# A change to a kernel

A Trainium2 kernel in Tile for eight cores. Each change is traced through the code before it is run; then its result is given, and at the end why.

## The inputs

From the reference program:

~~~python
kernel_name = 'mk_adaln_d1_jaxref_r4_85f897'
~~~

The reference program's inputs, by name, type and shape, before any split over the cores:

~~~text
L0_attn_x: bfloat16 [1, 2048, 1024]
L0_attn_Wq: bfloat16 [1024, 1024]
L0_attn_Wk: bfloat16 [1024, 256]
L0_attn_Wv: bfloat16 [1024, 256]
L0_attn_Wo: bfloat16 [1024, 1024]
L0_ffn_route_w: bfloat16 [8, 1024]
L0_ffn_A: bfloat16 [8, 16, 1024]
L0_ffn_Bw: bfloat16 [8, 1024, 16]
L0_c: bfloat16 [1, 1024]
L0_wmod: bfloat16 [1024, 6144]
~~~

## The kernel

This version passes the check below.

~~~python
from contextlib import ExitStack
import numpy as np
import concourse.bass as bass
from concourse import mybir
F32 = mybir.dt.float32
BF = mybir.dt.bfloat16
FP16 = mybir.dt.float16
U32 = mybir.dt.uint32
ACT = mybir.ActivationFunctionType
ALU = mybir.AluOpType
AX = mybir.AxisListType
ET = mybir.EngineType
PSUM = bass.MemoryType.PSUM
GROUPS = [list(range(8))]
MESH = ("core_a", "core_b", "hbm")
SCALE = 1.0 / float(np.sqrt(32.0))
STAND = 3.3 / (0.7978845608 * 32.0)
NC = 8
CT = 256
TK = 32
def input_shard_spec():
    return {
        "L0_attn_Wq": (None, MESH),
        "L0_attn_Wk": (None, MESH),
        "L0_attn_Wv": (None, MESH),
    }
def _tables():
    import ml_dtypes
    bf = ml_dtypes.bfloat16
    inv = (1.0 / 500000.0 ** (np.arange(0, 32, 2, dtype=np.float32) / 32)).astype(np.float32)
    fr = np.outer(np.arange(2048, dtype=np.float32), inv).astype(np.float32)
    c, s = np.cos(fr), np.sin(fr)
    cc = np.concatenate([c, c], 1).reshape(16, 128, 32).transpose(1, 0, 2)
    ss = np.concatenate([s, s], 1).reshape(16, 128, 32).transpose(1, 0, 2)
    rope = np.stack([cc, ss], 2).reshape(128, 16 * 2 * 32).astype(np.float16)
    eye = np.eye(128, dtype=np.float32)
    i = np.arange(128)
    pm = 0.25 * np.concatenate([i[:, None] // 4 == i[None, :] // 4, i[:, None] % 32 == i[None, :] % 32], 1)
    pm = np.ascontiguousarray(pm).astype(np.float32)
    cmask = np.where(i[None, :] <= i[:, None], 0.0, -3e38).astype(np.float32)
    iota = np.tile(np.arange(8, dtype=np.float32), (128, 1))
    f32c = np.ascontiguousarray(np.concatenate([eye, cmask, iota], 1)).astype(np.float32)
    dm = np.zeros((128, 4, 128), np.float32)
    for j in range(2):
        for t in range(64):
            dm[64 * j + t, 0, t] = 1.0
            dm[64 * j + t, 1, 64 + t] = 1.0
            dm[64 * j + t, 2, :t] = -1e30
            dm[64 * j + t, 3, :64 + t] = -1e30
    bfc = np.concatenate([dm.reshape(128, 512), eye], 1).astype(bf)
    return dict(rope=rope, pm=pm, f32c=f32c, bfc=bfc, eyeh=eye.astype(np.float16))
def kernel(tc, ins, outs):
    nc = tc.nc
    tb = {k: nc.inline_tensor(v, name="k_" + k) for k, v in _tables().items()}
    with ExitStack() as st:
        _body(tc, nc, ins, outs[0], tb, st)
def _after(tc, inst, dep):
    tc.add_manual_dep(inst.ins, dep.ins.name, mybir.DependencyInfo(
        mybir.DependencyClass.Sync, mybir.DependencyReason.DATA), reason="order")
def _body(tc, nc, ins, out, tb, st):
    x = ins["L0_attn_x"]
    cst = st.enter_context(tc.sbuf_pool(name="cst", bufs=1))
    big = st.enter_context(tc.sbuf_pool(name="big", bufs=1))
    wk = st.enter_context(tc.sbuf_pool(name="wk", bufs=3))
    ppool = st.enter_context(tc.sbuf_pool(name="pp", bufs=6))
    ps_s = st.enter_context(tc.tile_pool(name="ps_s", bufs=2, space=PSUM))
    ps_v = st.enter_context(tc.tile_pool(name="ps_v", bufs=1, space=PSUM))
    ps_m = st.enter_context(tc.tile_pool(name="ps_m", bufs=3, space=PSUM))
    def mm(shape, dt, name):
        return ps_m.tile(shape, dt, tag="mm", name=name)
    nc.scalar.preload_act_table_set("natural_log_exp_and_others")
    pid = nc.sync.partition_id()
    cb_ = cst.tile([128, 8], BF, name="c_in")
    nc.scalar.dma_start(out=cb_[:], in_=ins["L0_c"][0, :].rearrange("(p k) -> p k", k=8))
    wm = big.tile([128, 6, 8, 128], BF, name="wm")
    wmv = ins["L0_wmod"].rearrange("(p k) (m c) -> p k m c", k=8, m=6)
    def load_wm(m):
        return nc.sync.dma_start(out=wm[:, m], in_=wmv[:, :, m, bass.ds(pid * 128, 128)])
    xo = big.tile([128, NC, 256], BF, name="xo")
    xv = x[0].rearrange("(c s) (h d) -> h s c d", c=NC, h=4)
    xa = big.tile([128, NC, 256], BF, name="xa")
    xav = x[0].rearrange("(c r t) (h f) -> r (t h) c f", c=NC, r=8, h=4)
    nc.sync.dma_start(out=xa[:, 0, :], in_=xav[bass.ds(pid, 1), :, 0, :].rearrange("o p f -> (o p) f"))
    load_wm(1)
    load_wm(0)
    pmt = cst.tile([128, 2, 128], F32, name="pmt")
    nc.scalar.dma_start(out=pmt[:].rearrange("p a b -> p (a b)"), in_=tb["pm"][:, :])
    idh = cst.tile([128, 128], FP16, name="idh")
    nc.scalar.dma_start(out=idh[:], in_=tb["eyeh"][:, :])
    wqkv = big.tile([128, 8, 192], BF, name="wqkv")
    nc.scalar.dma_start(out=wqkv[:, :, 0:128], in_=ins["L0_attn_Wq"].rearrange("(k p) n -> p k n", p=128))
    nc.scalar.dma_start(out=wqkv[:, :, 128:160], in_=ins["L0_attn_Wk"].rearrange("(k p) n -> p k n", p=128))
    nc.sync.dma_start(out=wqkv[:, :, 160:192], in_=ins["L0_attn_Wv"].rearrange("(k p) n -> p k n", p=128))
    nc.sync.dma_start(out=xa[:, 1:NC, :], in_=xav[bass.ds(pid, 1), :, 1:NC, :].rearrange("o p c f -> (o p) c f"))
    rope = cst.tile([128, 16, 2, 32], FP16, name="rope")
    nc.sync.dma_start(out=rope[:].rearrange("p t a d -> p (t a d)"), in_=tb["rope"][:, :])
    fc = cst.tile([128, 264], F32, name="fc")
    nc.sync.dma_start(out=fc[:], in_=tb["f32c"][:, :])
    bfc = cst.tile([128, 640], BF, name="bfc")
    nc.sync.dma_start(out=bfc[:], in_=tb["bfc"][:, :])
    eyef, cmask, iota8 = fc[:, 0:128], fc[:, 128:256], fc[:, 256:264]
    dm = bfc[:, 0:512].rearrange("p (a b) -> p a b", a=4)
    idb = bfc[:, 512:640]
    wo = big.tile([128, 8, 1024], BF, name="wo")
    an = big.tile([128, 1024], BF, name="an")
    rn = big.tile([8, 1024], BF, name="rn")
    bwn = big.tile([128, 8, 8, 16], BF, name="bwn")
    def late_loads(dep):
        L = [load_wm(m) for m in (2, 4, 3, 5)]
        for h in range(4):
            L.append(nc.sync.dma_start(out=xo[32 * h:32 * h + 32, :, :], in_=xv[h, bass.ds(pid * TK, TK), :, :]))
        L.append(nc.sync.dma_start(out=an[:], in_=ins["L0_ffn_A"].rearrange("e r d -> (e r) d")))
        L.append(nc.sync.dma_start(out=rn[:], in_=ins["L0_ffn_route_w"][:, :]))
        L.append(nc.sync.dma_start(out=bwn[:], in_=ins["L0_ffn_Bw"].rearrange("e (j p) r -> p e j r", p=128)))
        L.append(nc.sync.dma_start(out=wo[:], in_=ins["L0_attn_Wo"].rearrange("(k p) n -> p k n", p=128)))
        _after(tc, L[0], dep)
    q4s = [big.tile([128, 2, 4, 64], FP16, name=f"q4_{c}") for c in range(NC)]
    k4s = [big.tile([128, 2, 2, 64], FP16, name=f"k4_{c}") for c in range(NC)]
    V = big.tile([128, 16, 33], BF, name="V")
    ones = cst.tile([128, 128], F32, name="ones")
    onesh = cst.tile([1, 128], FP16, name="onesh")
    half = cst.tile([128, 2], F32, name="half")
    Lst = cst.tile([128, NC, 8], F32, name="Lst")
    nc.gpsimd.memset(half[:, 0:1], -0.5)
    nc.gpsimd.memset(half[:, 1:2], 0.5)
    nc.gpsimd.memset(onesh[:], 1.0)
    nc.gpsimd.memset(V[:, :, 32:33], 1.0)
    nc.gpsimd.memset(ones[:], 1.0)
    def init_qk(c):
        nc.gpsimd.memset(q4s[c][:, :, :, 32:64], 0.0)
        nc.gpsimd.memset(k4s[c][:, :, :, 32:33], 1.0)
        nc.gpsimd.memset(k4s[c][:, :, :, 33:64], 0.0)
    for c in range(3):
        init_qk(c)
    scs = cst.tile([128, 8, 3], BF, name="scs")
    def silu_c():
        cf = cst.tile([128, 8], F32, name="cf")
        nc.vector.tensor_copy(cf[:], cb_[:])
        ce = cst.tile([128, 8], F32, name="ce")
        nc.scalar.activation(ce[:], cf[:], ACT.Exp, scale=-1.0)
        nc.vector.tensor_scalar(ce[:], ce[:], 1.0, None, op0=ALU.add)
        nc.vector.reciprocal(ce[:], ce[:])
        nc.vector.tensor_tensor(cf[:], cf[:], ce[:], op=ALU.mult)
        res = cst.tile([128, 8], F32, name="res")
        nc.vector.tensor_copy(scs[:, :, 0], cf[:])
        nc.vector.tensor_tensor(res[:], cf[:], scs[:, :, 0], op=ALU.subtract)
        nc.vector.tensor_copy(scs[:, :, 1], res[:])
        nc.vector.tensor_tensor(res[:], res[:], scs[:, :, 1], op=ALU.subtract)
        nc.vector.tensor_copy(scs[:, :, 2], res[:])
    def mods(ms, tag):
        n = len(ms)
        pm = mm([128, n, 3], F32, "pm" + tag)
        for i, m in enumerate(ms):
            for k in range(8):
                nc.tensor.matmul(pm[:, i, :], lhsT=wm[:, m, k, :], rhs=scs[:, k, :],
                                 start=(k == 0), stop=(k == 7))
        mod1 = cst.tile([128, n], F32, name="mod1" + tag)
        nc.vector.tensor_reduce(mod1[:], pm[:], axis=AX.X, op=ALU.add)
        mod = cst.tile([128, 8, n], F32, name="mod" + tag)
        with tc.collective(replica_groups=GROUPS, shared_outs=[mod[:]], sems=1, stream="m" + tag) as cc:
            (recv,) = cc.sems
            inc = cc.remote_dma_broadcast_einops(mod[:], mod1[:], remote_sem=recv, repeat="R p f -> S p R f")
            cc.wait_inc(recv, inc, acquire=[mod[:]])
        return {m: mod[:, :, i] for i, m in enumerate(ms)}
    def ln_stats(srcs, tag, w):
        n = len(srcs)
        st6 = wk.tile([128, n, 6], F32, tag="st6" + tag, name="st6" + tag)
        mv = wk.tile([128, 2, n], F32, tag="mv" + tag, name="mv" + tag)
        for i, src in enumerate(srcs):
            nc.vector.bn_stats(st6[:, i, :], src)
            nc.vector.bn_aggr(mv[:, :, i], st6[:, i, :])
        pl = mm([128, 2, n], F32, "pl")
        nc.tensor.matmul(pl[:].rearrange("p a n -> p (a n)"), lhsT=pmt[:, w, :], rhs=mv[:].rearrange("p a n -> p (a n)"),
                         start=True, stop=True)
        ms = wk.tile([128, 2, n], F32, tag="ms" + tag, name="ms" + tag)
        nc.vector.tensor_copy(ms[:], pl[:])
        return mv, ms
    def ln_var(mv, ms, tag, w):
        n = mv.shape[2]
        d = wk.tile([128, n], F32, tag="d" + tag, name="d" + tag)
        nc.vector.tensor_tensor(d[:], mv[:, 0, :], ms[:, 0, :], op=ALU.subtract)
        nc.vector.tensor_tensor(d[:], d[:], d[:], op=ALU.mult)
        pl2 = mm([128, n], F32, "pl2")
        nc.tensor.matmul(pl2[:], lhsT=pmt[:, w, :], rhs=d[:], start=True, stop=True)
        rs = wk.tile([128, n], F32, tag="rs" + tag, name="rs" + tag)
        nc.vector.scalar_tensor_tensor(rs[:], pl2[:], 1e-5, ms[:, 1, :], op0=ALU.add, op1=ALU.add)
        nc.gpsimd.tensor_tensor(rs[:], rs[:], half[:, 0:1].to_broadcast([128, n]), op=ALU.pow)
        return rs
    def xhat(src, ms, rs, i, tag):
        xh = wk.tile([128, 256], FP16, tag="xh" + tag, name="xh" + tag)
        nc.vector.tensor_scalar(xh[:], src, ms[:, 0, i:i + 1], rs[:, i:i + 1], op0=ALU.subtract, op1=ALU.mult)
        return xh
    def xh_transposed(xh, dst, order):
        pt = mm([128, 2, 128], FP16, "pth")
        for k in range(2):
            nc.tensor.transpose(pt[:, k, :], xh[:, k * 128:(k + 1) * 128], idh[:])
        nc.vector.tensor_copy(dst.rearrange("p (h k) t -> p k h t", h=4),
                              pt[:].rearrange("p k (%s) -> p k h t" % order, h=4))
    hTg = [big.tile([128, 8, 8, TK], FP16, name=f"hTg{c}") for c in range(NC)]
    def ln1(cs):
        t = "1" if len(cs) == 1 else "n"
        mv, ms = ln_stats([xa[:, c, :] for c in cs], t, 0)
        yield 1
        rs = ln_var(mv, ms, t, 0)
        yield 3
        for i, c in enumerate(cs):
            xh = xhat(xa[:, c, :], ms, rs, i, "1")
            yield 1
            hown = big.tile([128, 8, TK], FP16, name=f"hown{c}")
            xh_transposed(xh, hown[:], "t h")
            g = hTg[c]
            with tc.collective(replica_groups=GROUPS, shared_outs=[g[:]], sems=1, stream=f"h{c % 2}") as cc:
                (recv,) = cc.sems
                inc = cc.remote_dma_broadcast_einops(g[:], hown[:], remote_sem=recv, repeat="R p k t -> S p k R t")
                cc.wait_inc(recv, inc, acquire=[g[:]])
            yield 1
    P = {}
    def prep_post():
        M2 = mods((2, 4, 3, 5), "b")
        def gate(raw, name):
            sg = cst.tile([128, 8], F32, name=name + "_s")
            nc.vector.tensor_scalar(sg[:], raw, 0.0, 2.0, op0=ALU.is_ge, op1=ALU.mult)
            mg = cst.tile([128, 8], F32, name=name + "_m")
            nc.vector.tensor_scalar(mg[:], raw, -1.0, None, op0=ALU.mult)
            nc.vector.tensor_tensor(mg[:], mg[:], raw, op=ALU.max)
            nc.vector.tensor_scalar(mg[:], mg[:], 0.25, None, op0=ALU.max)
            nc.vector.tensor_scalar(sg[:], sg[:], -1.0, None, op0=ALU.add)
            nc.vector.tensor_tensor(mg[:], mg[:], sg[:], op=ALU.mult)
            return mg
        arr = big.tile([128, 8, 136], BF, name="arr")
        pa = mm([128, 8, 128], BF, "pa")
        for k in range(8):
            nc.tensor.transpose(pa[:, k, :], an[:, k * 128:(k + 1) * 128], idb)
        nc.vector.tensor_copy(arr[:, :, 0:128], pa[:])
        yield 1
        pr = mm([128, 8, 8], BF, "pr")
        for k in range(8):
            nc.tensor.transpose(pr[:, k, :], rn[:, k * 128:(k + 1) * 128], idb[0:8, 0:8])
        nc.vector.tensor_copy(arr[:, :, 128:136], pr[:])
        yield 2
        ga = gate(M2[2], "ga")
        gab = big.tile([128, 256], F32, name="gab")
        pg = mm([128, 256], F32, "pg")
        for h in range(4):
            dg = wk.tile([128, 2, 128], F32, tag="dg", name="dg")
            for k in range(2):
                nc.vector.tensor_scalar(dg[:, k, :], eyef, ga[:, h * 2 + k:h * 2 + k + 1], None, op0=ALU.mult)
            yield 1
            nc.tensor.matmul(pg[32 * h:32 * h + 32, :], lhsT=ones[:, 0:32], rhs=dg[:].rearrange("p a b -> p (a b)"),
                             start=True, stop=True, tile_position=(0, 32 * h), skip_group_check=True)
        nc.vector.tensor_copy(gab[:], pg[:])
        yield 1
        cb1 = cst.tile([128, 8], F32, name="cb1")
        nc.vector.tensor_scalar(cb1[:], M2[4], 1.0, None, op0=ALU.add)
        sbh = cst.tile([128, 8], FP16, name="sbh")
        nc.vector.tensor_copy(sbh[:], M2[3])
        ar = big.tile([128, 8, 144], FP16, name="ar")
        rf = wk.tile([128, 8, 8], F32, tag="rf", name="rf")
        nc.vector.tensor_tensor(rf[:], arr[:, :, 128:136], cb1[:].unsqueeze(2).to_broadcast([128, 8, 8]), op=ALU.mult)
        nc.vector.tensor_copy(ar[:, :, 128:136], rf[:])
        nc.vector.tensor_tensor(ar[:, :, 136:144], rf[:], ar[:, :, 128:136], op=ALU.subtract)
        for k in range(8):
            nc.vector.tensor_scalar(ar[:, k, 0:128], arr[:, k, 0:128], cb1[:, k:k + 1], None, op0=ALU.mult)
        yield 1
        pb_ = mm([1, 136], F32, "pbias")
        for k in range(8):
            nc.tensor.matmul(pb_[:], lhsT=sbh[:, k:k + 1], rhs=arr[:, k, :], start=(k == 0), stop=(k == 7))
        abf = cst.tile([1, 136], F32, name="abf")
        nc.vector.tensor_copy(abf[:], pb_[:])
        ab = cst.tile([1, 144], FP16, name="ab")
        nc.vector.tensor_copy(ab[:, 0:136], abf[:])
        nc.vector.tensor_tensor(ab[:, 136:144], abf[:, 128:136], ab[:, 128:136], op=ALU.subtract)
        yield 1
        gb = gate(M2[5], "gb")
        bwr = big.tile([128, 8, 8, 16], BF, name="bwr")
        for j in range(8):
            nc.vector.tensor_scalar(bwr[:, j], bwn[:, :, j, :], gb[:, j:j + 1], None, op0=ALU.mult)
        yield 2
        pb = mm([128, 8, 128], BF, "pb")
        for j in range(8):
            nc.tensor.transpose(pb[:, j, :], bwr[:, j].rearrange("p e r -> p (e r)"), idb)
        bwg = big.tile([128, 1024], BF, name="bwg")
        nc.vector.tensor_copy(bwg[:], pb[:].rearrange("p a b -> p (a b)"))
        P.update(gab=gab, ar=ar, ab=ab, bwg=bwg)
        yield 1
    kT = big.tile([128, 2048], FP16, name="kT")
    qT = big.tile([128, 2, 2048], FP16, name="qT")
    wf = big.tile([128, 8, 192], FP16, name="wf")
    wb = cst.tile([1, 192], FP16, name="wb")
    kap = cst.tile([128, 1], F32, name="kap")
    def fold_wqkv(M):
        ca1 = cst.tile([128, 8], F32, name="ca1")
        nc.vector.tensor_scalar(ca1[:], M[1], 1.0, None, op0=ALU.add)
        sah = cst.tile([128, 8], FP16, name="sah")
        nc.vector.tensor_copy(sah[:], M[0])
        for k in range(8):
            nc.vector.tensor_scalar(wf[:, k, :], wqkv[:, k, :], ca1[:, k:k + 1], None, op0=ALU.mult)
        pb = mm([1, 192], F32, "pbq")
        for k in range(8):
            nc.tensor.matmul(pb[:], lhsT=sah[:, k:k + 1], rhs=wqkv[:, k, :], start=(k == 0), stop=(k == 7))
        nc.vector.tensor_copy(wb[:], pb[:])
    def stand_scale():
        sq = cst.tile([128, 8, 32], F32, name="sq")
        nc.vector.tensor_tensor(sq[:], wf[:, :, 128:160], wf[:, :, 128:160], op=ALU.mult)
        s1 = cst.tile([128, 1], F32, name="s1")
        nc.vector.tensor_reduce(s1[:], sq[:].rearrange("p a b -> p (a b)"), axis=AX.X, op=ALU.add)
        pk = mm([128, 1], F32, "pkap")
        nc.tensor.matmul(pk[:], lhsT=ones[:], rhs=s1[:], start=True, stop=True)
        nc.vector.tensor_copy(kap[:], pk[:])
        nc.gpsimd.tensor_tensor(kap[:], kap[:], half[:, 1:2], op=ALU.pow)
        nc.vector.tensor_scalar(kap[:], kap[:], -STAND, None, op0=ALU.mult)
    def exact_block0():
        q4, k4 = q4s[0], k4s[0]
        pt = mm([128, 3, 128], FP16, "pt0")
        for p in range(2):
            nc.tensor.transpose(pt[:, p, :], q4[:, 0, 2 * p:2 * p + 2, :].rearrange("p h d -> p (h d)"), idh[:])
        nc.tensor.transpose(pt[:, 2, :], k4[:, 0].rearrange("p j d -> p (j d)"), idh[:])
        qk0 = wk.tile([128, 3, 128], FP16, tag="qk0", name="qk0")
        nc.vector.tensor_copy(qk0[:], pt[:])
        mx = wk.tile([128, 2, 2], F32, tag="mx", name="mx")
        pdd = [mm([128, 2, 128], F32, "s00") for j in range(2)]
        for p in range(2):
            for j in range(2):
                nc.tensor.matmul(pdd[j][:, p, :], lhsT=qk0[64 * j:64 * j + 32, p, :],
                                 rhs=qk0[64 * j:64 * j + 32, 2, :], start=True, stop=True,
                                 tile_position=(64 * j, 0))
        for j in range(2):
            sm = wk.tile([128, 2, 128], F32, tag="sm", name="sm")
            nc.vector.tensor_tensor(sm[:], pdd[j][:], cmask.unsqueeze(1).to_broadcast([128, 2, 128]), op=ALU.add)
            nc.vector.tensor_reduce(mx[:, :, j], sm[:], axis=AX.X, op=ALU.max)
        nc.vector.tensor_scalar(q4[:, 0, :, 32], mx[:].rearrange("p a j -> p (a j)"), -1.0, None, op0=ALU.mult)
    first_mm = []
    def qkv(c):
        q4, k4 = q4s[c], k4s[c]
        ps = mm([128, 2, 192], F32, "qkv")
        def rope_of(b0, n):
            bs = slice(b0, b0 + n)
            t0 = c * 2 + b0
            A = wk.tile([128, 2, 5, 32], FP16, tag="rA", name="rA")
            B = wk.tile([128, 2, 5, 32], FP16, tag="rB", name="rB")
            src = ps[:, bs, 0:160].rearrange("p b (h d) -> p b h d", d=32)
            nc.vector.tensor_tensor(A[:, bs], src, rope[:, t0:t0 + n, 0, :].unsqueeze(2).to_broadcast([128, n, 5, 32]), op=ALU.mult)
            nc.vector.tensor_tensor(B[:, bs], src, rope[:, t0:t0 + n, 1, :].unsqueeze(2).to_broadcast([128, n, 5, 32]), op=ALU.mult)
            nc.vector.tensor_tensor(q4[:, bs, :, 0:16], A[:, bs, 0:4, 0:16], B[:, bs, 0:4, 16:32], op=ALU.subtract)
            nc.vector.tensor_tensor(q4[:, bs, :, 16:32], A[:, bs, 0:4, 16:32], B[:, bs, 0:4, 0:16], op=ALU.add)
            def kb(t, lo):
                return t[:, bs, 4:5, lo:lo + 16].to_broadcast([128, n, 2, 16])
            nc.vector.tensor_tensor(k4[:, bs, :, 0:16], kb(A, 0), kb(B, 16), op=ALU.subtract)
            nc.vector.tensor_tensor(k4[:, bs, :, 16:32], kb(A, 16), kb(B, 0), op=ALU.add)
            nc.vector.tensor_copy(V[:, t0:t0 + n, 0:32], ps[:, bs, 160:192])
        def stand_of(b0, n):
            l1 = wk.tile([128, 2, 4], F32, tag="l1", name="l1")
            nc.vector.tensor_reduce(l1[:, b0:b0 + n], q4[:, b0:b0 + n, :, 0:32], axis=AX.X, op=ALU.add,
                                    apply_absolute_value=True)
            nc.vector.tensor_scalar(q4[:, b0:b0 + n, :, 32], l1[:, b0:b0 + n], kap[:, 0:1], None, op0=ALU.mult)
        for b in range(2):
            for k in range(8):
                i = nc.tensor.matmul(ps[:, b, :],
                                     lhsT=hTg[c][:, k, 4 * b:4 * b + 4, :].rearrange("p r t -> p (r t)"),
                                     rhs=wf[:, k, :], start=(k == 0), stop=False)
                if not first_mm:
                    first_mm.append(i)
                if k == 3:
                    yield 1
            nc.tensor.matmul(ps[:, b, :], lhsT=onesh[0:1, :], rhs=wb[:], start=False, stop=True)
            if c == 0:
                rope_of(b, 1)
                if b == 0:
                    exact_block0()
                else:
                    stand_of(1, 1)
            elif b == 1:
                rope_of(0, 2)
                stand_of(0, 2)
            yield 1
        yield 2
        pq = mm([128, 3, 256], FP16, "pq")
        for b in range(2):
            for p in range(2):
                nc.tensor.transpose(pq[:, p, b * 128:(b + 1) * 128],
                                    q4[:, b, 2 * p:2 * p + 2, :].rearrange("p h d -> p (h d)"), idh[:])
            nc.tensor.transpose(pq[:, 2, b * 128:(b + 1) * 128], k4[:, b].rearrange("p j d -> p (j d)"), idh[:])
        nc.vector.tensor_copy(kT[:, c * CT:(c + 1) * CT], pq[:, 2, :])
        nc.vector.tensor_copy(qT[:, :, c * CT:(c + 1) * CT], pq[:, 0:2, :])
        yield 1
    ctx = {}
    cgs = {}
    def emit_S(stp):
        c, kb = stp["k"]
        off = max(0, kb - 2 * c) * 128
        s = ps_s.tile([128, 2, 2, CT], F32, tag="s", name="s")
        diag = kb >= 2 * c
        for p in range(2):
            if diag:
                for t in range(2):
                    for j in range(2):
                        r = slice(64 * j, 64 * j + 64)
                        nc.tensor.matmul(s[:, j, p, off:off + 128], lhsT=dm[r, t, :], rhs=dm[r, 2 + t, :],
                                         start=(t == 0), stop=False, tile_position=(64 * j, 0),
                                         skip_group_check=True)
            for j in range(2):
                nc.tensor.matmul(s[:, j, p, off:], lhsT=kT[64 * j:64 * j + 33, kb * 128:(kb + 1) * 128],
                                 rhs=qT[64 * j:64 * j + 33, p, c * CT + off:(c + 1) * CT],
                                 start=not diag, stop=True, tile_position=(64 * j, 0),
                                 skip_group_check=True)
        Pt = ppool.tile([128, 2, 2, CT], BF, tag="P", name="P")
        nc.scalar.activation(Pt[:, :, :, off:], s[:, :, :, off:], ACT.Exp, scale=SCALE)
        stp["P"] = Pt
    def emit_PV(stp):
        c, kb = stp["k"]
        if kb == 0:
            ctx[c] = ps_v.tile([128, 2, 2, 2, 33], F32, tag="pv", name="pv")
        pv = ctx[c]
        Pt = stp["P"]
        for j in range(2):
            for p in range(2):
                for b in range(max(0, kb - 2 * c), 2):
                    nc.tensor.matmul(pv[:, j, p, b, :], lhsT=Pt[:, j, p, b * 128:(b + 1) * 128], rhs=V[:, kb, :],
                                     start=(kb == 0 and j == 0 and b == 0 and p == 0), stop=(kb == 2 * c + b),
                                     skip_group_check=True)
        if kb < 2 * c + 1:
            return
        ctxn = wk.tile([128, 2, 2, 2, 32], BF, tag="ctxn", name="ctxn")
        L = Lst[:, c, :].rearrange("p (j q b) -> p j q b", j=2, q=2)
        nc.vector.tensor_copy(L, pv[:, :, :, :, 32])
        rc = wk.tile([128, 2, 2, 2], F32, tag="rc", name="rc")
        nc.vector.reciprocal(rc[:], L)
        for j in range(2):
            nc.vector.tensor_tensor(ctxn[:, :, :, j, :].rearrange("t b p d -> t p b d"), pv[:, j, :, :, 0:32],
                                    rc[:, j].unsqueeze(3).to_broadcast([128, 2, 2, 32]), op=ALU.mult)
        ctx[c] = ctxn
    def send_ctx(c):
        ctxn = ctx[c]
        pc = mm([128, CT], BF, "pc")
        for b in range(2):
            nc.tensor.transpose(pc[:, b * 128:(b + 1) * 128], ctxn[:, b].rearrange("p a b d -> p (a b d)"), idb)
        ctxT = wk.tile([128, 8, TK], BF, tag="ctxT", name="ctxT")
        nc.vector.tensor_copy(ctxT[:].rearrange("p s t -> p (s t)"), pc[:])
        cg = big.tile([128, 8, TK], BF, name=f"cg{c}")
        with tc.collective(replica_groups=GROUPS, shared_outs=[cg[:]], sems=1, stream=f"a{c % 2}") as cc:
            (recv,) = cc.sems
            inc = cc.remote_dma_broadcast_einops(cg[:], ctxT[:], remote_sem=recv, rearrange="R p S t -> S p R t")
            cc.wait_inc(recv, inc, acquire=[cg[:]])
        cgs[c] = cg
    def post(c):
        cg = cgs[c]
        gab, ar, ab, bwg = P["gab"], P["ar"], P["ab"], P["bwg"]
        w = mm([128, 256], F32, "w")
        for r in range(8):
            for n in range(4):
                nc.tensor.matmul(w[32 * n:32 * n + 32, :], lhsT=cg[:, r, :], rhs=wo[:, r, n * 256:(n + 1) * 256],
                                 start=(r == 0), stop=(r == 7), tile_position=(0, 32 * n), skip_group_check=True)
            if r == 3:
                yield 1
        x1 = wk.tile([128, 256], F32, tag="x1", name="x1")
        nc.vector.tensor_tensor(x1[:], w[:], gab[:], op=ALU.mult)
        nc.vector.tensor_tensor(x1[:], x1[:], xo[:, c, :], op=ALU.add)
        mv, ms = ln_stats([x1[:]], "2", 1)
        yield 3
        rs = ln_var(mv, ms, "2", 1)
        xh = xhat(x1[:], ms, rs, 0, "2")
        yield 3
        h2 = wk.tile([128, 8, TK], FP16, tag="h2", name="h2")
        xh_transposed(xh, h2[:], "h t")
        yield 2
        pr = mm([TK, 144], F32, "pr2")
        for k in range(8):
            nc.tensor.matmul(pr[:], lhsT=h2[:, k, :], rhs=ar[:, k, :], start=(k == 0), stop=False)
        nc.tensor.matmul(pr[:], lhsT=onesh[0:1, 0:TK], rhs=ab[:], start=False, stop=True)
        lg = wk.tile([TK, 16], F32, tag="lg", name="lg")
        nc.vector.tensor_copy(lg[:], pr[:, 128:144])
        nc.vector.tensor_tensor(lg[:, 0:8], lg[:, 0:8], lg[:, 8:16], op=ALU.add)
        m8 = wk.tile([TK, 8], F32, tag="m8", name="m8")
        nc.vector.max(m8[:], lg[:, 0:8])
        i8 = wk.tile([TK, 8], U32, tag="i8", name="i8")
        nc.vector.max_index(i8[:], m8[:], lg[:, 0:8])
        ix = wk.tile([TK, 1], F32, tag="ix", name="ix")
        nc.vector.tensor_copy(ix[:], i8[:, 0:1])
        rw = wk.tile([TK, 8], F32, tag="rw", name="rw")
        nc.vector.tensor_scalar(rw[:], iota8[0:TK], ix[:, 0:1], m8[:, 0:1], op0=ALU.is_equal, op1=ALU.mult)
        wh = wk.tile([TK, 8, 16], BF, tag="wh", name="wh")
        nc.vector.tensor_tensor(wh[:], pr[:, 0:128].rearrange("p (e r) -> p e r", r=16),
                                rw[:].unsqueeze(2).to_broadcast([TK, 8, 16]), op=ALU.mult)
        yield 4
        pw = mm([128, TK], BF, "pw")
        nc.tensor.transpose(pw[:], wh[:].rearrange("p e r -> p (e r)"), idb[0:TK, 0:TK])
        whT = wk.tile([128, TK], BF, tag="whT", name="whT")
        nc.vector.tensor_copy(whT[:], pw[:])
        yield 2
        po = mm([128, 256], F32, "po")
        for n in range(4):
            nc.tensor.matmul(po[32 * n:32 * n + 32, :], lhsT=whT[:], rhs=bwg[:, n * 256:(n + 1) * 256],
                             start=True, stop=True, tile_position=(0, 32 * n), skip_group_check=True)
        x2 = wk.tile([128, 256], BF, tag="x2", name="x2")
        nc.vector.tensor_tensor(x2[:], po[:], x1[:], op=ALU.add)
        og = big.tile([128, 8, 256], BF, name=f"og{c}")
        with tc.collective(replica_groups=GROUPS, shared_outs=[og[:]], sems=1, stream=f"o{c % 2}") as cc:
            (recv,) = cc.sems
            inc = cc.remote_dma_broadcast_einops(og[:], x2[:], remote_sem=recv, repeat="R p f -> S p R f")
            cc.wait_inc(recv, inc, acquire=[og[:]])
        for h in range(4):
            eng = nc.scalar if (c == NC - 1 and h % 2) else nc.sync
            eng.dma_start(out=out[0, c * CT:(c + 1) * CT, h * 256:(h + 1) * 256].rearrange("(r t) d -> t r d", t=TK),
                          in_=og[32 * h:32 * h + 32])
        yield 1
    def run(*gens):
        for g in gens:
            for _ in g:
                pass
    silu_c()
    M1 = mods((0, 1), "a")
    run(ln1([0]))
    run(ln1([1, 2, 3]))
    fold_wqkv(M1)
    stand_scale()
    for c in range(3, NC):
        init_qk(c)
    run(qkv(0))
    late_loads(first_mm[0])
    steps = [dict(k=(c, kb)) for c in range(NC) for kb in range(2 * c + 2)]
    tasks = [("q1", lambda: qkv(1)), ("q2", lambda: qkv(2)), ("l", lambda: ln1([4, 5, 6, 7])), ("q3", lambda: qkv(3)),
             ("pp", prep_post), ("q4", lambda: qkv(4)), ("p0", lambda: post(0)), ("q5", lambda: qkv(5)),
             ("p1", lambda: post(1)), ("p2", lambda: post(2)), ("q6", lambda: qkv(6)), ("p3", lambda: post(3)),
             ("q7", lambda: qkv(7)), ("p4", lambda: post(4)), ("p5", lambda: post(5)), ("p6", lambda: post(6))]
    need = {"p%d" % c: c for c in range(NC)}
    sent = {}
    done = set()
    active = []
    LA = 2
    def startable(name, i):
        if name[0] == "p" and name != "pp":
            return "pp" in done and sent.get(need[name], 10 ** 6) + 4 <= i
        return True
    def fill(i, budget):
        n = 0
        while n < budget:
            while tasks and len(active) < 3 and startable(tasks[0][0], i):
                nm, f = tasks.pop(0)
                active.append([nm, f(), i])
            prog = False
            for a in list(active):
                if a[2] <= i:
                    try:
                        a[2] = i + next(a[1])
                    except StopIteration:
                        active.remove(a)
                        done.add(a[0])
                    prog = True
                    n += 1
                    break
            if not prog:
                return
    def force(name):
        while name not in done:
            if not any(a[0] == name for a in active):
                nm, f = tasks.pop(0)
                active.append([nm, f(), 0])
                continue
            for a in list(active):
                for _ in a[1]:
                    pass
                done.add(a[0])
                active.remove(a)
                if a[0] == name:
                    break
    emitted = 0
    for i, s in enumerate(steps):
        c = s["k"][0]
        while emitted < min(len(steps), i + 1 + LA):
            ce = steps[emitted]["k"][0]
            if ce > 0:
                force("q%d" % ce)
            emit_S(steps[emitted])
            emitted += 1
        fill(i, 3 if i < 12 else 2)
        emit_PV(s)
        if i + 1 == len(steps) or steps[i + 1]["k"][0] != c:
            send_ctx(c)
            sent[c] = i
    while active or tasks:
        force((active[0][0] if active else tasks[0][0]))
    run(post(NC - 1))
~~~

## The check

Each version is built for the chip and then run in the instruction-level simulator with its race detector on. The run must end, and the outputs must be finite and agree with the reference within bounds. A version can fail by a data race, a semaphore race, a deadlock, NaN or inf, wrong values, a read of memory that it has not written, or a refusal by the build. The simulator fills memory that was never written with NaN and refuses most reads of bytes that still belong to an earlier tile. Tile gives a tile its slot at its first write; tiles of one tag take their slots in the order in which the code first writes them, while other ready work may be reordered; a deadlock over slots is found when the kernel is built.

## Change 1, to the kernel above

~~~diff
--- before.py
+++ after.py
@@ -40,14 +40,8 @@
     cmask = np.where(i[None, :] <= i[:, None], 0.0, -3e38).astype(np.float32)
     iota = np.tile(np.arange(8, dtype=np.float32), (128, 1))
     f32c = np.ascontiguousarray(np.concatenate([eye, cmask, iota], 1)).astype(np.float32)
-    dm = np.zeros((128, 4, 128), np.float32)
-    for j in range(2):
-        for t in range(64):
-            dm[64 * j + t, 0, t] = 1.0
-            dm[64 * j + t, 1, 64 + t] = 1.0
-            dm[64 * j + t, 2, :t] = -1e30
-            dm[64 * j + t, 3, :64 + t] = -1e30
-    bfc = np.concatenate([dm.reshape(128, 512), eye], 1).astype(bf)
+    km = np.where(i[None, :] < i[:, None], -1e30, 0.0)
+    bfc = np.concatenate([km, eye], 1).astype(bf)
     return dict(rope=rope, pm=pm, f32c=f32c, bfc=bfc, eyeh=eye.astype(np.float16))
 def kernel(tc, ins, outs):
     nc = tc.nc
@@ -88,32 +82,34 @@
     idh = cst.tile([128, 128], FP16, name="idh")
     nc.scalar.dma_start(out=idh[:], in_=tb["eyeh"][:, :])
     wqkv = big.tile([128, 8, 192], BF, name="wqkv")
-    nc.scalar.dma_start(out=wqkv[:, :, 0:128], in_=ins["L0_attn_Wq"].rearrange("(k p) n -> p k n", p=128))
-    nc.scalar.dma_start(out=wqkv[:, :, 128:160], in_=ins["L0_attn_Wk"].rearrange("(k p) n -> p k n", p=128))
+    nc.sync.dma_start(out=wqkv[:, :, 0:128], in_=ins["L0_attn_Wq"].rearrange("(k p) n -> p k n", p=128))
+    nc.sync.dma_start(out=wqkv[:, :, 128:160], in_=ins["L0_attn_Wk"].rearrange("(k p) n -> p k n", p=128))
     nc.sync.dma_start(out=wqkv[:, :, 160:192], in_=ins["L0_attn_Wv"].rearrange("(k p) n -> p k n", p=128))
     nc.sync.dma_start(out=xa[:, 1:NC, :], in_=xav[bass.ds(pid, 1), :, 1:NC, :].rearrange("o p c f -> (o p) c f"))
     rope = cst.tile([128, 16, 2, 32], FP16, name="rope")
     nc.sync.dma_start(out=rope[:].rearrange("p t a d -> p (t a d)"), in_=tb["rope"][:, :])
     fc = cst.tile([128, 264], F32, name="fc")
     nc.sync.dma_start(out=fc[:], in_=tb["f32c"][:, :])
-    bfc = cst.tile([128, 640], BF, name="bfc")
+    bfc = cst.tile([128, 256], BF, name="bfc")
     nc.sync.dma_start(out=bfc[:], in_=tb["bfc"][:, :])
     eyef, cmask, iota8 = fc[:, 0:128], fc[:, 128:256], fc[:, 256:264]
-    dm = bfc[:, 0:512].rearrange("p (a b) -> p a b", a=4)
-    idb = bfc[:, 512:640]
+    kmask, idb = bfc[:, 0:128], bfc[:, 128:256]
     wo = big.tile([128, 8, 1024], BF, name="wo")
     an = big.tile([128, 1024], BF, name="an")
     rn = big.tile([8, 1024], BF, name="rn")
     bwn = big.tile([128, 8, 8, 16], BF, name="bwn")
-    def late_loads(dep):
-        L = [load_wm(m) for m in (2, 4, 3, 5)]
+    def late1(dep):
+        for m in (2, 4, 3, 5):
+            _after(tc, load_wm(m), dep)
+        _after(tc, nc.sync.dma_start(out=an[:], in_=ins["L0_ffn_A"].rearrange("e r d -> (e r) d")), dep)
+        _after(tc, nc.sync.dma_start(out=rn[:], in_=ins["L0_ffn_route_w"][:, :]), dep)
+    def late2(dep):
         for h in range(4):
-            L.append(nc.sync.dma_start(out=xo[32 * h:32 * h + 32, :, :], in_=xv[h, bass.ds(pid * TK, TK), :, :]))
-        L.append(nc.sync.dma_start(out=an[:], in_=ins["L0_ffn_A"].rearrange("e r d -> (e r) d")))
-        L.append(nc.sync.dma_start(out=rn[:], in_=ins["L0_ffn_route_w"][:, :]))
-        L.append(nc.sync.dma_start(out=bwn[:], in_=ins["L0_ffn_Bw"].rearrange("e (j p) r -> p e j r", p=128)))
-        L.append(nc.sync.dma_start(out=wo[:], in_=ins["L0_attn_Wo"].rearrange("(k p) n -> p k n", p=128)))
-        _after(tc, L[0], dep)
+            _after(tc, nc.sync.dma_start(out=xo[32 * h:32 * h + 32, :, :], in_=xv[h, bass.ds(pid * TK, TK), :, :]), dep)
+        wov = ins["L0_attn_Wo"].rearrange("(k p) n -> p k n", p=128)
+        for k in range(0, 8, 2):
+            _after(tc, nc.sync.dma_start(out=wo[:, k:k + 2], in_=wov[:, k:k + 2]), dep)
+        _after(tc, nc.sync.dma_start(out=bwn[:], in_=ins["L0_ffn_Bw"].rearrange("e (j p) r -> p e j r", p=128)), dep)
     q4s = [big.tile([128, 2, 4, 64], FP16, name=f"q4_{c}") for c in range(NC)]
     k4s = [big.tile([128, 2, 2, 64], FP16, name=f"k4_{c}") for c in range(NC)]
     V = big.tile([128, 16, 33], BF, name="V")
@@ -130,7 +126,10 @@
         nc.gpsimd.memset(q4s[c][:, :, :, 32:64], 0.0)
         nc.gpsimd.memset(k4s[c][:, :, :, 32:33], 1.0)
         nc.gpsimd.memset(k4s[c][:, :, :, 33:64], 0.0)
-    for c in range(3):
+    kT2 = big.tile([128, 2, 2048], FP16, name="kT2")
+    nc.vector.memset(kT2[64:128, 0, :], 0.0)
+    nc.vector.memset(kT2[0:64, 1, :], 0.0)
+    for c in range(2):
         init_qk(c)
     scs = cst.tile([128, 8, 3], BF, name="scs")
     def silu_c():
@@ -169,17 +168,20 @@
         for i, src in enumerate(srcs):
             nc.vector.bn_stats(st6[:, i, :], src)
             nc.vector.bn_aggr(mv[:, :, i], st6[:, i, :])
+        return mv
+    def ln_mean(mv, tag, w):
+        n = mv.shape[2]
         pl = mm([128, 2, n], F32, "pl")
         nc.tensor.matmul(pl[:].rearrange("p a n -> p (a n)"), lhsT=pmt[:, w, :], rhs=mv[:].rearrange("p a n -> p (a n)"),
                          start=True, stop=True)
         ms = wk.tile([128, 2, n], F32, tag="ms" + tag, name="ms" + tag)
         nc.vector.tensor_copy(ms[:], pl[:])
-        return mv, ms
-    def ln_var(mv, ms, tag, w):
-        n = mv.shape[2]
         d = wk.tile([128, n], F32, tag="d" + tag, name="d" + tag)
         nc.vector.tensor_tensor(d[:], mv[:, 0, :], ms[:, 0, :], op=ALU.subtract)
         nc.vector.tensor_tensor(d[:], d[:], d[:], op=ALU.mult)
+        return ms, d
+    def ln_rstd(ms, d, tag, w):
+        n = d.shape[1]
         pl2 = mm([128, n], F32, "pl2")
         nc.tensor.matmul(pl2[:], lhsT=pmt[:, w, :], rhs=d[:], start=True, stop=True)
         rs = wk.tile([128, n], F32, tag="rs" + tag, name="rs" + tag)
@@ -187,7 +189,7 @@
         nc.gpsimd.tensor_tensor(rs[:], rs[:], half[:, 0:1].to_broadcast([128, n]), op=ALU.pow)
         return rs
     def xhat(src, ms, rs, i, tag):
-        xh = wk.tile([128, 256], FP16, tag="xh" + tag, name="xh" + tag)
+        xh = wk.tile([128, 256], FP16, tag="xh" + tag, name="xh" + tag, bufs=4)
         nc.vector.tensor_scalar(xh[:], src, ms[:, 0, i:i + 1], rs[:, i:i + 1], op0=ALU.subtract, op1=ALU.mult)
         return xh
     def xh_transposed(xh, dst, order):
@@ -196,16 +198,20 @@
             nc.tensor.transpose(pt[:, k, :], xh[:, k * 128:(k + 1) * 128], idh[:])
         nc.vector.tensor_copy(dst.rearrange("p (h k) t -> p k h t", h=4),
                               pt[:].rearrange("p k (%s) -> p k h t" % order, h=4))
+    gathered = set()
     hTg = [big.tile([128, 8, 8, TK], FP16, name=f"hTg{c}") for c in range(NC)]
     def ln1(cs):
-        t = "1" if len(cs) == 1 else "n"
-        mv, ms = ln_stats([xa[:, c, :] for c in cs], t, 0)
-        yield 1
-        rs = ln_var(mv, ms, t, 0)
+        t = "n%d" % len(cs)
+        mv = ln_stats([xa[:, c, :] for c in cs], t, 0)
         yield 3
+        ms, d = ln_mean(mv, t, 0)
+        yield 2
+        rs = ln_rstd(ms, d, t, 0)
+        yield 2
+        xhs = [xhat(xa[:, c, :], ms, rs, i, "1") for i, c in enumerate(cs)]
+        yield 2
         for i, c in enumerate(cs):
-            xh = xhat(xa[:, c, :], ms, rs, i, "1")
-            yield 1
+            xh = xhs[i]
             hown = big.tile([128, 8, TK], FP16, name=f"hown{c}")
             xh_transposed(xh, hown[:], "t h")
             g = hTg[c]
@@ -213,6 +219,7 @@
                 (recv,) = cc.sems
                 inc = cc.remote_dma_broadcast_einops(g[:], hown[:], remote_sem=recv, repeat="R p k t -> S p k R t")
                 cc.wait_inc(recv, inc, acquire=[g[:]])
+            gathered.add(c)
             yield 1
     P = {}
     def prep_post():
@@ -245,7 +252,7 @@
             dg = wk.tile([128, 2, 128], F32, tag="dg", name="dg")
             for k in range(2):
                 nc.vector.tensor_scalar(dg[:, k, :], eyef, ga[:, h * 2 + k:h * 2 + k + 1], None, op0=ALU.mult)
-            yield 1
+            yield 2
             nc.tensor.matmul(pg[32 * h:32 * h + 32, :], lhsT=ones[:, 0:32], rhs=dg[:].rearrange("p a b -> p (a b)"),
                              start=True, stop=True, tile_position=(0, 32 * h), skip_group_check=True)
         nc.vector.tensor_copy(gab[:], pg[:])
@@ -283,7 +290,6 @@
         nc.vector.tensor_copy(bwg[:], pb[:].rearrange("p a b -> p (a b)"))
         P.update(gab=gab, ar=ar, ab=ab, bwg=bwg)
         yield 1
-    kT = big.tile([128, 2048], FP16, name="kT")
     qT = big.tile([128, 2, 2048], FP16, name="qT")
     wf = big.tile([128, 8, 192], FP16, name="wf")
     wb = cst.tile([1, 192], FP16, name="wb")
@@ -317,6 +323,7 @@
         nc.tensor.transpose(pt[:, 2, :], k4[:, 0].rearrange("p j d -> p (j d)"), idh[:])
         qk0 = wk.tile([128, 3, 128], FP16, tag="qk0", name="qk0")
         nc.vector.tensor_copy(qk0[:], pt[:])
+        yield 1
         mx = wk.tile([128, 2, 2], F32, tag="mx", name="mx")
         pdd = [mm([128, 2, 128], F32, "s00") for j in range(2)]
         for p in range(2):
@@ -329,7 +336,7 @@
             nc.vector.tensor_tensor(sm[:], pdd[j][:], cmask.unsqueeze(1).to_broadcast([128, 2, 128]), op=ALU.add)
             nc.vector.tensor_reduce(mx[:, :, j], sm[:], axis=AX.X, op=ALU.max)
         nc.vector.tensor_scalar(q4[:, 0, :, 32], mx[:].rearrange("p a j -> p (a j)"), -1.0, None, op0=ALU.mult)
-    first_mm = []
+    first_mm = {}
     def qkv(c):
         q4, k4 = q4s[c], k4s[c]
         ps = mm([128, 2, 192], F32, "qkv")
@@ -358,29 +365,30 @@
                 i = nc.tensor.matmul(ps[:, b, :],
                                      lhsT=hTg[c][:, k, 4 * b:4 * b + 4, :].rearrange("p r t -> p (r t)"),
                                      rhs=wf[:, k, :], start=(k == 0), stop=False)
-                if not first_mm:
-                    first_mm.append(i)
-                if k == 3:
+                if c not in first_mm:
+                    first_mm[c] = i
+                if k % 2 == 1 and k < 7:
                     yield 1
             nc.tensor.matmul(ps[:, b, :], lhsT=onesh[0:1, :], rhs=wb[:], start=False, stop=True)
             if c == 0:
                 rope_of(b, 1)
-                if b == 0:
-                    exact_block0()
-                else:
+                if b == 1:
                     stand_of(1, 1)
+                    yield 2
+                    yield from exact_block0()
             elif b == 1:
                 rope_of(0, 2)
                 stand_of(0, 2)
             yield 1
-        yield 2
+        yield 4
         pq = mm([128, 3, 256], FP16, "pq")
         for b in range(2):
             for p in range(2):
                 nc.tensor.transpose(pq[:, p, b * 128:(b + 1) * 128],
                                     q4[:, b, 2 * p:2 * p + 2, :].rearrange("p h d -> p (h d)"), idh[:])
             nc.tensor.transpose(pq[:, 2, b * 128:(b + 1) * 128], k4[:, b].rearrange("p j d -> p (j d)"), idh[:])
-        nc.vector.tensor_copy(kT[:, c * CT:(c + 1) * CT], pq[:, 2, :])
+        nc.vector.tensor_copy(kT2[0:64, 0, c * CT:(c + 1) * CT], pq[0:64, 2, :])
+        nc.vector.tensor_copy(kT2[64:128, 1, c * CT:(c + 1) * CT], pq[64:128, 2, :])
         nc.vector.tensor_copy(qT[:, :, c * CT:(c + 1) * CT], pq[:, 0:2, :])
         yield 1
     ctx = {}
@@ -390,19 +398,13 @@
         off = max(0, kb - 2 * c) * 128
         s = ps_s.tile([128, 2, 2, CT], F32, tag="s", name="s")
         diag = kb >= 2 * c
-        for p in range(2):
+        for j in range(2):
             if diag:
-                for t in range(2):
-                    for j in range(2):
-                        r = slice(64 * j, 64 * j + 64)
-                        nc.tensor.matmul(s[:, j, p, off:off + 128], lhsT=dm[r, t, :], rhs=dm[r, 2 + t, :],
-                                         start=(t == 0), stop=False, tile_position=(64 * j, 0),
-                                         skip_group_check=True)
-            for j in range(2):
-                nc.tensor.matmul(s[:, j, p, off:], lhsT=kT[64 * j:64 * j + 33, kb * 128:(kb + 1) * 128],
-                                 rhs=qT[64 * j:64 * j + 33, p, c * CT + off:(c + 1) * CT],
-                                 start=not diag, stop=True, tile_position=(64 * j, 0),
-                                 skip_group_check=True)
+                nc.tensor.matmul(s[:, j, :, off:off + 128], lhsT=idb, rhs=kmask.unsqueeze(1).to_broadcast([128, 2, 128]),
+                                 start=True, stop=False, skip_group_check=True)
+            nc.tensor.matmul(s[:, j, :, off:], lhsT=kT2[:, j, kb * 128:(kb + 1) * 128],
+                             rhs=qT[:, :, c * CT + off:(c + 1) * CT],
+                             start=not diag, stop=True, skip_group_check=True)
         Pt = ppool.tile([128, 2, 2, CT], BF, tag="P", name="P")
         nc.scalar.activation(Pt[:, :, :, off:], s[:, :, :, off:], ACT.Exp, scale=SCALE)
         stp["P"] = Pt
@@ -455,9 +457,11 @@
         x1 = wk.tile([128, 256], F32, tag="x1", name="x1")
         nc.vector.tensor_tensor(x1[:], w[:], gab[:], op=ALU.mult)
         nc.vector.tensor_tensor(x1[:], x1[:], xo[:, c, :], op=ALU.add)
-        mv, ms = ln_stats([x1[:]], "2", 1)
+        mv = ln_stats([x1[:]], "2", 1)
         yield 3
-        rs = ln_var(mv, ms, "2", 1)
+        ms, d = ln_mean(mv, "2", 1)
+        yield 2
+        rs = ln_rstd(ms, d, "2", 1)
         xh = xhat(x1[:], ms, rs, 0, "2")
         yield 3
         h2 = wk.tile([128, 8, TK], FP16, tag="h2", name="h2")
@@ -493,7 +497,7 @@
                              start=True, stop=True, tile_position=(0, 32 * n), skip_group_check=True)
         x2 = wk.tile([128, 256], BF, tag="x2", name="x2")
         nc.vector.tensor_tensor(x2[:], po[:], x1[:], op=ALU.add)
-        og = big.tile([128, 8, 256], BF, name=f"og{c}")
+        og = big.tile([128, 8, 256], BF, name=f"og{c % 4}", tag=f"og{c % 4}")
         with tc.collective(replica_groups=GROUPS, shared_outs=[og[:]], sems=1, stream=f"o{c % 2}") as cc:
             (recv,) = cc.sems
             inc = cc.remote_dma_broadcast_einops(og[:], x2[:], remote_sem=recv, repeat="R p f -> S p R f")
@@ -507,72 +511,89 @@
         for g in gens:
             for _ in g:
                 pass
+    l0 = ln1([0])
+    next(l0)
     silu_c()
+    next(l0)
+    next(l0)
+    next(l0)
     M1 = mods((0, 1), "a")
-    run(ln1([0]))
-    run(ln1([1, 2, 3]))
+    run(l0)
     fold_wqkv(M1)
     stand_scale()
-    for c in range(3, NC):
+    for c in range(2, NC):
         init_qk(c)
-    run(qkv(0))
-    late_loads(first_mm[0])
+    junk = ps_v.tile([128, 512], F32, tag="pv", name="junk")
+    for _ in range(10):
+        nc.tensor.matmul(junk[:], lhsT=idh[:], rhs=wf[:, 0:2, :].rearrange("p a b -> p (a b)"), start=True, stop=True)             if False else nc.tensor.matmul(junk[:, 0:384], lhsT=idb, rhs=wqkv[:, 0:2, :].rearrange("p a b -> p (a b)"),
+                                           start=True, stop=True)
     steps = [dict(k=(c, kb)) for c in range(NC) for kb in range(2 * c + 2)]
-    tasks = [("q1", lambda: qkv(1)), ("q2", lambda: qkv(2)), ("l", lambda: ln1([4, 5, 6, 7])), ("q3", lambda: qkv(3)),
+    tasks = [("l1", lambda: ln1([1, 2, 3])), ("q0", lambda: qkv(0)), ("q1", lambda: qkv(1)),
+             ("l4", lambda: ln1([4, 5, 6, 7])), ("q2", lambda: qkv(2)), ("q3", lambda: qkv(3)),
              ("pp", prep_post), ("q4", lambda: qkv(4)), ("p0", lambda: post(0)), ("q5", lambda: qkv(5)),
              ("p1", lambda: post(1)), ("p2", lambda: post(2)), ("q6", lambda: qkv(6)), ("p3", lambda: post(3)),
              ("q7", lambda: qkv(7)), ("p4", lambda: post(4)), ("p5", lambda: post(5)), ("p6", lambda: post(6))]
-    need = {"p%d" % c: c for c in range(NC)}
     sent = {}
     done = set()
     active = []
     LA = 2
+    pe = [0.0]
+    mm0 = nc.tensor.matmul
     def startable(name, i):
+        if name[0] == "q":
+            return int(name[1:]) in gathered
         if name[0] == "p" and name != "pp":
-            return "pp" in done and sent.get(need[name], 10 ** 6) + 4 <= i
+            return "pp" in done and sent.get(int(name[1:]), 10 ** 6) + 4 <= i
         return True
+    def cost():
+        return 0
+    def advance(a, i):
+        try:
+            a[2] = i + next(a[1])
+        except StopIteration:
+            active.remove(a)
+            done.add(a[0])
     def fill(i, budget):
         n = 0
         while n < budget:
-            while tasks and len(active) < 3 and startable(tasks[0][0], i):
-                nm, f = tasks.pop(0)
-                active.append([nm, f(), i])
-            prog = False
-            for a in list(active):
-                if a[2] <= i:
-                    try:
-                        a[2] = i + next(a[1])
-                    except StopIteration:
-                        active.remove(a)
-                        done.add(a[0])
-                    prog = True
-                    n += 1
-                    break
-            if not prog:
+            k = 0
+            while k < len(tasks) and len(active) < 3:
+                if startable(tasks[k][0], i):
+                    nm, f = tasks.pop(k)
+                    active.append([nm, f(), i])
+                else:
+                    k += 1
+                    if k > 2:
+                        break
+            a = next((a for a in active if a[2] <= i), None)
+            if a is None:
                 return
+            advance(a, i)
+            n += 1
     def force(name):
+        if name[0] == "q" and int(name[1:]) not in gathered:
+            force("l1" if int(name[1:]) < 4 else "l4")
         while name not in done:
-            if not any(a[0] == name for a in active):
-                nm, f = tasks.pop(0)
-                active.append([nm, f(), 0])
-                continue
-            for a in list(active):
-                for _ in a[1]:
-                    pass
-                done.add(a[0])
-                active.remove(a)
-                if a[0] == name:
-                    break
+            a = next((a for a in active if a[0] == name), None)
+            if a is None:
+                k = next(k for k, t in enumerate(tasks) if t[0] == name)
+                nm, f = tasks.pop(k)
+                a = [nm, f(), 0]
+                active.append(a)
+            advance(a, 0)
+    for i in range(-14, 0):
+        fill(i, 2)
+    late1(first_mm[0])
     emitted = 0
     for i, s in enumerate(steps):
         c = s["k"][0]
         while emitted < min(len(steps), i + 1 + LA):
-            ce = steps[emitted]["k"][0]
-            if ce > 0:
-                force("q%d" % ce)
+            force("q%d" % steps[emitted]["k"][0])
+            if steps[emitted]["k"] == (3, 0):
+                late2(first_mm[3])
             emit_S(steps[emitted])
             emitted += 1
-        fill(i, 3 if i < 12 else 2)
+        fill(i, 2)
         emit_PV(s)
         if i + 1 == len(steps) or steps[i + 1]["k"][0] != c:
             send_ctx(c)
~~~

### Trace

1. The diff, in order.
- `_tables`: `dm` (four 128-wide blocks) becomes `km`; `bfc` shrinks from 640 to 256 columns.
- Loads: Wq and Wk go to `nc.sync`. `late_loads` splits into `late1` (wm 2,4,3,5, an, rn) and `late2` (xo, wo in four pieces, bwn), every load with a manual dependency.
- `kT` becomes `kT2` [128,2,2048] with two vector memsets; `init_qk` is split 2/6 instead of 3/5.
- `ln_stats`/`ln_var` become `ln_stats`/`ln_mean`/`ln_rstd`; tag `xh…` gets `bufs=4`; `ln1` makes all its `xh` first; the set `gathered` is new.
- `prep_post` yields 2 per `dg`; `exact_block0` becomes a generator run after b=1; `first_mm` is a dict.
- `emit_S`: full 128-row matmuls and one mask matmul per j.
- `og` uses tags `og0..og3`.
- Driver: `junk` in tag `pv`, a new task list, `startable`, `fill`, `force`, and a 14-trip warm-up.

2. Mask. The Trainium skill gives matmul as `lhsT.T @ rhs`. With `lhsT=idb`, output row m is `kmask[m, n]`, where m is the key and n the query. `km` is -1e30 where n < m, the causal rule; the old `dm` masked columns `:t` for key t, the same set. Both operands are bf16 in SBUF, and the broadcast is a zero step in a free dimension of 2×128 columns. Closed.

3. PSUM of S. `s` [128,2,2,256] F32 is 4096 bytes, so each j is one bank. For diagonal kb=2c, off=0: the mask matmul with `start=True` clears the bits of bank j and writes columns 0:128 of both p. The second, `start=False`, adds there and finds clear bits at 128:256, so it overwrites, as the skill's PSUM page states. For kb=2c+1, off=128, both matmuls cover 128:256. Off the diagonal, `start=not diag` is True and N=512, one bank. ACT reads only `off:`. Correct.

4. Contraction over 128 rows. Transposed k4 rows are 64j+d, with d<32 keys, d=32 one, and 33..63 zero. `kT2[0:64,0]` and `kT2[64:128,1]` are copied in `qkv`; the other halves come from `nc.vector.memset(kT2[64:128, 0, :], 0.0)` and its twin. So plane j meets only the qT rows of head j. Could qT hold NaN in rows 33..63? `init_qk` memsets `q4s[c][:, :, :, 32:64]`, for c≥2 before the task loop. Every byte is written before it is read.

5. Space. PSUM: ps_s 2×2, ps_v 1, ps_m 3, total 8 banks; `junk` [128,512] F32 is 2048 bytes, one bank. SBUF: four `og` tiles fewer (-16 KiB), `kT2` +4 KiB, `xh` +1 KiB, and small statistics; a net shrink. In the `junk` line `if False else` selects the second matmul, bf16 by bf16, 384 columns; both `idb` and `wqkv` are loaded earlier in the code. Nothing reads `junk`, so it releases tag `pv`.

6. Warm-up trips. At i=-14 the tasks started are l1, q0 and l4 (q1 is not gathered). Advances: -14 l1,q0; -13 q0,l4; -12 q0; -11 l1,q0; -10 q0,l4; -9 l1,q0; -8 q0,l4; -7 l1 (three `xh`) and q0 (b=1 ends, `ps` last read); -6 l4 (four `xh`); -5 l1 c=1, q0 exact part one; -4 l1 c=2, q0 the two `s00` tiles; -3 l1 c=3, q0; -2 l1 ends, l4 c=4; -1 l4 c=5, q1's first matmuls.
Does tag `xh1` lock? Seven tiles are asked of four slots at i=-6. The waiting writes need l1's transposes, which come later in code. Those need `xh` already written and a `pth` slot in `mm`, and none of the intervening `mm` tiles needs l4's `xh`. They are ready work, so slots free. No cycle.
The two `s00` at i=-4 need two `mm` slots; q0's `ps` is free and no other task holds one.

7. Main trips. i=0: `force("q0")` and `force("q1")` finish both; q2 and q3 start. i=2: l4 ends, pp starts. i=4: q2 is forced, q4 starts, pp runs `mods`. `late1` ran before i=0, so wm, an and rn have writers.
Does pp read `bwn` before `late2`? pp advances at 4, 5, 7, 9, 11 at the earliest, then needs five more with waits of 2,2,1,1, so `bwr` comes at about 18. `late2` is called when step (3,0), index 12, is emitted, at i=10, after `force("q3")`, by which time `first_mm[3]` is set. The order holds. `wo` and `xo` are read by posts, which wait for `"pp" in done`.

8. `mm` slots (3). At i=9 q3's `ps`, q4's `ps` and `pg` are all live. At i=10 q3 is forced: its rope reads release `ps` before its `pq`. q5 then starts, so at i=11 `pg`, q4 and q5 hold all three, and `send_ctx(2)` writes `pc`. Is this a deadlock? `pc` waits for a release that lies later in code: q4's remaining matmuls, its bias matmul and `rope_of`. They need `hTg[4]`, `wf`, tags rA/rB/l1 and V, none of which waits on `pc`. The PV matmuls lying between need tag `pv`, released by the vector reads into `ctxn`, not by `pc`; `ctxn` has three slots. Other ready work may be reordered, so q4 completes and `pc` gets its slot. The other holders (`w`, `pg`) likewise finish without a new `mm` tile. Closed.

9. Posts. Tag `x1` is held through a post and has three slots; `fill` caps `active` at 3, and a fourth entry by `force` in the step loop is only a `q`. The tail forces finish one task at a time. p0..p6 keep list order, and post(7) runs alone last. No over-demand.

10. `og` reuse. og(4) takes the slot of og(0), and peers write it remotely. Could a fast peer write while a slow core's output DMA still reads? The tile's slot is released only after the four `dma_start` reads, and a collective with `shared_outs` sends ready signals that its peers wait for. Tile orders the local ready signal after the release. The collective's internals are not printed, so some risk stays here. Streams alternate by parity, so og(0) and og(4) use `o0` in order on every core.

11. Collective order. `h` collectives are issued for c=0..7 in order on all cores, because the schedule depends only on Python state. The semaphores come from `cc.sems` each time. `gathered.add(c)` follows the wait, so each `qkv(c)` is traced after `hTg[c]` is written.

12. `exact_block0` now writes `q4[:, 0, :, 32]` after b=1, still before the `pq` transposes of c=0; `stand_of(1,1)` touches only b=1. `kap` comes from `stand_scale` earlier. Values are unchanged. The normalisation split keeps its formulas, with `d` made in `ln_mean` and read in `ln_rstd`.

13. Weighing. No certain fault was met. The riskiest access is the remote write into a reused `og` slot, closed by the collective's ready handshake after the slot's release; next is the `mm` tag at i=11, closed by q4's ability to finish alone. The forecast is a pass.

Verdict before the run: it passes the check (chance of passing: 80 in 100).

### Result

The version passed the check.

## Why change 1 passed

A near version read memory that it had not written, or went out of bounds:

~~~text
concourse.bass_interp.WorkerFailure: Worker process crashed during simulation: 1 (exit code 1), 3 (exit code 1), 5 (exit code 1), 6 (exit code 1), 7 (exit code 1), 8 (exit code 1)
Worker 1 raised RuntimeError: Attempt to read data for sbuf tensor hTg1_182 (id: 44) accessed memory that's uninitialized
(The other workers' errors are in this exception's `raised`, and on stderr.)
~~~

From that version to this one:

~~~diff
--- before.py
+++ after.py
@@ -190,5 +190,5 @@
         return rs
     def xhat(src, ms, rs, i, tag):
-        xh = wk.tile([128, 256], FP16, tag="xh" + tag, name="xh" + tag)
+        xh = wk.tile([128, 256], FP16, tag="xh" + tag, name="xh" + tag, bufs=4)
         nc.vector.tensor_scalar(xh[:], src, ms[:, 0, i:i + 1], rs[:, i:i + 1], op0=ALU.subtract, op1=ALU.mult)
         return xh
@@ -199,4 +199,5 @@
         nc.vector.tensor_copy(dst.rearrange("p (h k) t -> p k h t", h=4),
                               pt[:].rearrange("p k (%s) -> p k h t" % order, h=4))
+    gathered = set()
     hTg = [big.tile([128, 8, 8, TK], FP16, name=f"hTg{c}") for c in range(NC)]
     def ln1(cs):
@@ -208,7 +209,8 @@
         rs = ln_rstd(ms, d, t, 0)
         yield 2
+        xhs = [xhat(xa[:, c, :], ms, rs, i, "1") for i, c in enumerate(cs)]
+        yield 2
         for i, c in enumerate(cs):
-            xh = xhat(xa[:, c, :], ms, rs, i, "1")
-            yield 2
+            xh = xhs[i]
             hown = big.tile([128, 8, TK], FP16, name=f"hown{c}")
             xh_transposed(xh, hown[:], "t h")
@@ -218,4 +220,5 @@
                 inc = cc.remote_dma_broadcast_einops(g[:], hown[:], remote_sem=recv, repeat="R p k t -> S p k R t")
                 cc.wait_inc(recv, inc, acquire=[g[:]])
+            gathered.add(c)
             yield 1
     P = {}
@@ -538,4 +541,6 @@
     mm0 = nc.tensor.matmul
     def startable(name, i):
+        if name[0] == "q":
+            return int(name[1:]) in gathered
         if name[0] == "p" and name != "pp":
             return "pp" in done and sent.get(int(name[1:]), 10 ** 6) + 4 <= i
@@ -567,4 +572,6 @@
             n += 1
     def force(name):
+        if name[0] == "q" and int(name[1:]) not in gathered:
+            force("l1" if int(name[1:]) < 4 else "l4")
         while name not in done:
             a = next((a for a in active if a[0] == name), None)
~~~

The place most likely to break is the read of `hTg[c]` in `qkv(c)`. With l1, q0 and l4 as generators in one task pool, a `qkv(c)` could be traced before the `ln1` collective that fills `hTg[c]`. Tile orders a read only after writes already traced, so such a read would have no writer. The line `return int(name[1:]) in gathered` in `startable` stops it; `force("l1" if int(name[1:]) < 4 else "l4")` in `force` guards the other path and does not fire in this schedule, where each c is gathered before its q is forced; `gathered.add(c)` stands after `cc.wait_inc(recv, inc, acquire=[g[:]])`. That call executes nothing itself; it makes this core's later reads and writes of `g` wait for the count, so tracing order is what matters.

The near version lacks these lines. Its `startable` let q1 start at i=-14 beside l1 and q0, and q1's first advance, at i=-13, traces matmuls on `hTg[1]` while l1 waits until -11 and has traced no collective. The message names the consequence: `hTg1_182` read while uninitialized; only `qkv(1)` reads that tile. The rule comes from the message and the code.

The `xhs` list with `bufs=4` is a second difference between the versions. Its pressure on slots closes because ready transposes free them.

On a chip. No chip run of this version is shown, and a pass in the simulator leaves that open.

The trace in hindsight. The forecast was right. Step 11 decided it: "each `qkv(c)` is traced after `hTg[c]` is written", with step 6 noting that q1 waits for the gather. Step 11 credits only `gathered.add(c)` and names neither the `startable` line, which holds q1 back, nor the `force` guard.

One count in step 7 is short. Step 7 says "pp advances at 4, 5, 7, 9, 11 at the earliest"; the yields after pp's start are 1, 2, then 2 for each `dg`, so an advance at 4 is next possible at 5, 7, 9, 11 and 13, which agrees; but "needs five more with waits of 2,2,1,1" lists four waits for five advances. The waits are 2, 2, 1, 1, 1: the last `dg` at 13, the copy to `gab` at 15, then 16, 17, and `bwr` at 18 at the earliest, as the step says. The order after i=10 holds.

Step 10 rested on the collective's unprinted internals; the result settles that doubt for the simulator only.

To carry over. When straight-line calls become interleaved generator tasks, check that every path that can start or force a reader, the forced one included, first traces the collective that writes its buffer.
